# A change to a kernel

A Trainium2 kernel in raw Bass. Each change is traced through the code before it is run; then its result is given, and at the end why.

## The inputs

From the reference program:

~~~python
kernel_name = 'mk_decoder_postln_d2_seqx_r2_49fa31'
~~~

The reference program's inputs, by name, type and shape:

~~~text
x: float32 [2, 2048, 512]
ctx_1024: float32 [2, 77, 512]
L0_attn_A: float32 [512, 16, 16]
L0_attn_Bp: float32 [512, 16]
L0_attn_Cp: float32 [512, 16]
L0_attn_Dp: float32 [512]
L0_attn_Wg: float32 [512, 512]
L0_attn_bg: float32 [512]
L0_attn_gamma: float32 [512]
L0_attn_beta: float32 [512]
L0_xattn_Wk: float32 [512, 512]
L0_xattn_Wv: float32 [512, 512]
L0_xattn_bv: float32 [512]
L0_xattn_Wq: float32 [512, 512]
L0_xattn_bq: float32 [512]
L0_xattn_Wo: float32 [512, 512]
L0_xattn_bo: float32 [512]
L0_ffn_w_gate: float32 [1536, 512]
L0_ffn_w_up: float32 [1536, 512]
L0_ffn_w_down: float32 [512, 1536]
L1_attn_in_proj_w: float32 [2048, 512]
L1_attn_conv_w: float32 [1024, 1, 4]
L1_attn_conv_b: float32 [1024]
L1_attn_x_proj_w: float32 [33, 1024]
L1_attn_dt_proj_w: float32 [1024, 1]
L1_attn_dt_proj_b: float32 [1024]
L1_attn_A_log: float32 [16]
L1_attn_D: float32 [1024]
L1_attn_out_proj_w: float32 [512, 1024]
L1_attn_ln_g: float32 [1024]
L1_attn_ln_b: float32 [1024]
L1_xattn_Wq: float32 [512, 512]
L1_xattn_bq: float32 [512]
L1_xattn_Wk: float32 [512, 512]
L1_xattn_bk: float32 [512]
L1_xattn_Wv: float32 [512, 512]
L1_xattn_bv: float32 [512]
L1_xattn_Wo: float32 [512, 512]
L1_xattn_bo: float32 [512]
L1_ffn_rhs: float32 [512, 512]
~~~

## The kernel

This version passes the check below. Parts that the changes do not touch are left out, as marked.

~~~python
from contextlib import ExitStack
import numpy as np
import concourse.bass as bass
from concourse import mybir
ALU = mybir.AluOpType
ACT = mybir.ActivationFunctionType
AX = mybir.AxisListType
F32 = mybir.dt.float32
BF16 = mybir.dt.bfloat16
B, L, D = 2, 2048, 512
T = B * L
P = 128
KD = D // P
LC = 77
# ... lines 15 to 17 left out
TAU = 16
# ... lines 19 to 35 left out
    def sb(self, name, shape, dt=F32):
        return self.ctx.enter_context(self.nc.sbuf_tensor(f"{self.stage}_{name}", shape, dt))
    def ps(self, name, shape, dt=F32):
        return self.ctx.enter_context(self.nc.psum_tensor(f"{self.stage}_{name}", shape, dt))
# ... lines 40 to 51 left out
        ps = s.ps("ps", [P, 2, KD, NT])
# ... lines 53 to 112 left out
        msk, idn = s.sb("msk", [P, P]), s.sb("idn", [P, P])
        e0s = s.sb("e0s", [P, 1])
        zero = s.sb("zero", [P, KD, TAU])
# ... lines 116 to 123 left out
        cst, zset, seen, out_d, h_tr, h_te = s.sem("cst"), s.sem("zset"), s.sem("seen"), s.sem("out_d"), s.sem("h_tr"), s.sem("h_te")
# ... lines 125 to 240 left out
def ssm_stage(nc, xgp, keep, hp_d, mask, ident, ygp):
    HB = G // GB
    with ExitStack() as ctx:
        s = Scope(nc, ctx, "ssm")
        msk, idn = s.sb("msk", [P, P]), s.sb("idn", [P, P])
# ... lines 246 to 251 left out
        S = s.sb("S", [P, 2, GB, CW])
# ... lines 253 to 255 left out
        cst, toep = s.sem("cst"), s.sem("toep")
# ... lines 257 to 376 left out
        one = s.sb("one", [1, P])
        kp = s.sb("kp", [P, KD, NC])
        vp = s.sb("vp", [P, KD, NC])
        ps = s.ps("ps", [P, 8, 512])
        ld, ones, mm, ev = s.sem("ld"), s.sem("ones"), s.sem("mm"), s.sem("ev")
# ... lines 382 to 442 left out
NU = 4
# ... lines 444 to 446 left out
        self.st = s.sb(name + "_st", [P, NU, parts, 6])
# ... lines 448 to 450 left out
        self.stats, self.seen, self.aggr, self.root, self.rstd = [
            s.sem(f"{name}_{n}") for n in ("stats", "seen", "aggr", "root", "rstd")]
    def mean_rstd(self, nc, dve, i):
        dve.wait_ge(self.stats, 1 + i * NU + NU)
        dve.sem_inc(self.seen)
        for u in range(NU):
            nc.vector.bn_aggr(self.mv[:, u], self.st[:, u]).then_inc(self.aggr, 1)
        dve.wait_ge(self.root, 1 + i + 1)
        nc.vector.reciprocal(self.rs[:], self.sd[:]).then_inc(self.rstd, 1)
        dve.wait_ge(self.rstd, 1 + i + 1)
    def take_root(self, nc, act, i, eps):
        act.wait_ge(self.aggr, 1 + i * NU + NU)
        nc.scalar.activation(self.sd[:], self.mv[:, :, 1], ACT.Sqrt, bias=eps).then_inc(self.root, 1)
    def apply(self, nc, out, src, u):
        return nc.vector.tensor_scalar(out, src, self.mv[:, u, 0:1], self.rs[:, u:u + 1], ALU.subtract, ALU.mult)
def attn0_stage(nc, ygp, x_d, gamma, beta, bo, ident, keep, x2_d, amax_d):
    SC = float(D) ** -0.5
    with ExitStack() as ctx:
        s = Scope(nc, ctx, "at0")
        idn = s.sb("idn", [P, P])
        gm, bt = s.sb("gm", [P, D]), s.sb("bt", [P, D])
        bor = s.sb("bor", [1, D])
        one = s.sb("one", [1, P])
        eps = s.sb("eps", [P, 1])
# ... lines 475 to 478 left out
        xt = s.sb("xt", [P, NU, KD, P])
        pr = s.sb("pr", [P, NU, LC])
        pt = s.sb("pt", [LC, NU, P])
        mx, nm, sm, rp = s.sb("mx", [P, NU]), s.sb("nm", [P, NU]), s.sb("sm", [P, NU]), s.sb("rp", [P, NU])
        am = s.sb("am", [P, T // P])
        big = s.ps("big", [P, NU, D])
# ... lines 485 to 490 left out
        xr = x_d.rearrange("(b j t) d -> b t j d", b=B, t=TAU)
# ... lines 492 to 549 left out
                    nc.tensor.transpose(sml[0:LC, u, P:2 * P], pr[:, u], idn[:]).then_inc(q["ptr"], 1)
# ... lines 551 to 599 left out
                    nc.vector.tensor_reduce(mx[:, u:u + 1], sml[:, u, 0:LC], AX.X, ALU.max).then_inc(q["mxo"], 1)
# ... lines 601 to 606 left out
                    nc.vector.tensor_scalar(pr[:, u], pr[:, u], rp[:, u:u + 1], None, ALU.mult).then_inc(q["prn"], 1)
                for u in range(NU):
                    dve.wait_ge(q["vo"], 1 + i * NU + u + 1)
                    nc.vector.tensor_tensor(x1[:, u], big[:, u], x1[:, u], ALU.add).then_inc(q["res"], 1)
# ... lines 611 to 619 left out
HID = 1536
HB_ = HID // P
MAGIC = 12582912.0
Q16 = 32767.0
TB = 512
def weights_stage(nc, w_up, w_gate, w_down, ident, upT, gateT, downT):
    with ExitStack() as ctx:
        s = Scope(nc, ctx, "wq")
        idn = s.sb("idn", [P, P])
        NB = 2
        w = s.sb("w", [P, NB, HID])
        sc, inv = s.sb("sc", [P, NB, HID // 32]), s.sb("inv", [P, NB, HID // 32])
        ps = s.ps("ps", [P, 4, 512])
        ld = [s.sem("ld0"), s.sem("ld1")]
        idl, mx, sk, iv, t1, t2, t3, tr, ev = [s.sem(n) for n in ("idl", "mx", "sk", "iv", "t1", "t2", "t3", "tr", "ev")]
# ... lines 635 to 692 left out
        self.ld, self.col, self.red, self.chain, self.ok = [s.sem(f"{name}_{n}") for n in ("ld", "col", "red", "chain", "ok")]
# ... lines 694 to 712 left out
def up_gate_stage(nc, scx, x2_d, amx_d, ident, upT, gateT, up_d, gate_d, amu_d, amg_d):
    with ExitStack() as ctx:
        s = Scope(nc, ctx, "ug")
        idn = s.sb("idn", [P, P])
        xs = Scale(s, "xs", T // P, (scx[:, 0:1], scx[:, 1:2]))
        x = s.sb("x", [P, 2, 4, D])
        xt = s.sb("xt", [P, 2, KD, TB])
# ... lines 720 to 723 left out
        ps = s.ps("ps", [P, 6, TB])
        cst, xin, qa, qb, trd, tev, mm, ev, mxd, am_out = [s.sem(n) for n in ("cst", "xin", "qa", "qb", "trd", "tev", "mm", "ev", "mxd", "am_out")]
        st = [s.sem(f"st{n}") for n in range(NO)]
        s.start()
        block = ctx.enter_context(nc.Block())
        NB = T // TB
        M = 2 * HB_
        xr = x2_d.rearrange("(n a p) d -> n p a d", a=4, p=P)
# ... lines 732 to 755 left out
        def _(dve):
            xs.dve_part(nc, dve)
            dve.wait_ge(xs.ok, 2)
            with dve.Fori(0, NB // 2) as i:
# ... lines 760 to 764 left out
                for v in range(2):
                    for m in range(M):
                        n = v * M + m
                        dve.wait_ge(ev, 1 + i * (2 * M) + n + 1)
                        nc.vector.tensor_reduce(am[:, bass.ds(i * 2 + v, 1), m % 2, m // 2], o[:, n % NO], AX.X, ALU.max,
                                                apply_absolute_value=True).then_inc(mxd, 1)
# ... lines 771 to 812 left out
def gate_chain_stage(nc, scx, gate_d, amg_d, g2_d, am2_d):
    NB = 4
    with ExitStack() as ctx:
# ... lines 816 to 820 left out
        seen = s.sem("seen")
        gin, a1, a2, sg, b1, b2, pr, mxd, st = [s.sem(n) for n in ("gin", "a1", "a2", "sg", "b1", "b2", "pr", "mxd", "st")]
# ... lines 823 to 874 left out
def product_stage(nc, scx, g2_d, up_d, am2_d, amu_d, o_d, amo_d):
    NB = 4
    with ExitStack() as ctx:
# ... lines 878 to 884 left out
        seen = s.sem("seen")
        un, gin, zin, a1, a2, b1, b2, pr, mxd, st = [s.sem(n) for n in ("un", "gin", "zin", "a1", "a2", "b1", "b2", "pr", "mxd", "st")]
# ... lines 887 to 935 left out
def down_stage(nc, scx, o_d, amo_d, downT, x2_d, x3_d):
    with ExitStack() as ctx:
# ... lines 938 to 940 left out
        eps = s.sb("eps", [P, 1])
# ... lines 942 to 945 left out
        ps = s.ps("ps", [P, NU, D])
        nn = Norms(s, "nn")
        un, st0, oin, xin, a1, a2, mm, res, yok, st = [s.sem(n) for n in ("un", "set", "oin", "xin", "a1", "a2", "mm", "res", "yok", "st")]
# ... lines 949 to 951 left out
        xr = x2_d.rearrange("(n a p) d -> n p a d", a=NU, p=P)
# ... lines 953 to 1027 left out
def inner_stage(nc, x3_d, ident, win_t, conv_w, conv_b, xp_t, xdt, dtw, dtb, a_log, sel_b, keepA, u_d, z_d, dt_d, w_d, xd_d, viol):
    with ExitStack() as ctx:
        s = Scope(nc, ctx, "in")
        idn = s.sb("idn", [P, P])
# ... lines 1032 to 1039 left out
        xt = s.sb("xt", [P, KD, TB])
# ... lines 1041 to 1053 left out
        ps = s.ps("ps", [P, 4, TB])
# ... lines 1055 to 1062 left out
        NB = T // TB
        xr = x3_d.rearrange("(n a p) d -> n p a d", a=4, p=P)
        NCST = 10
        u_v, dt_v, w_v = [d.rearrange("(c p) t -> p c t", p=P) for d in (u_d, dt_d, w_d)]
        def blocks(eng, front, pair, back):
            front(0, 0)
            with eng.Fori(0, NB // 2 - 1) as j:
                pair(j * 2 + 1, j * 2, 1)
                pair(j * 2 + 2, j * 2 + 1, 0)
            pair(NB - 1, NB - 2, 1)
            back(NB - 1, 1)
        @block.sync
        def _(sp):
            for t, v in ((idn, ident), (win, win_t.rearrange("(k p) e -> p k e", p=P)), (cw, conv_w), (cb, conv_b), (xp, xp_t), (xpd, xdt), (wd, dtw), (bd, dtb), (al, a_log), (sel, sel_b)):
                sp.dma_start(t[:], v).then_inc(q["cst"], 16)
            def load_x(n):
                sp.wait_ge(q["trd"], 1 + n)
                sp.sem_inc(q["sseen"])
                sp.dma_start(x[:], xr[bass.ds(n, 1)].rearrange("n p a d -> (n p) a d")).then_inc(q["xin"], 16)
            def store_z(n, c):
                sp.wait_ge(q["zev"], 1 + n * CB + c + 1)
                sp.sem_inc(q["sseen"])
# ... lines 1085 to 1087 left out
                sp.sem_inc(q["sseen"])
# ... lines 1089 to 1094 left out
                sp.sem_inc(q["sseen"])
                sp.dma_start(dst, src).then_inc(q[st], 16)
            def front(n, v):
                load_x(0)
                load_x(1)
                for c in range(CB):
                    store_z(n, c)
                store_u(n, v)
            def pair(n, m, v):
                if not (isinstance(n, int) and n == NB - 1):
                    load_x(n + 1)
                for c in range(CB):
                    store_z(n, c)
                    if c in (1, 5, 6):
                        store_back(m, {1: "xd", 5: "dt", 6: "w"}[c])
                store_u(n, v)
            def back(m, v):
                for which in ("xd", "dt", "w"):
                    store_back(m, which)
# ... lines 1114 to 1119 left out
        def _(pe):
# ... lines 1121 to 1129 left out
            def project(n, c):
                for h, evs in enumerate((q["xev"], q["zev"])):
                    pe.wait_ge(evs, 1 + n * CB + max(c - 1, 0))
                    for k in range(KD):
                        last = nc.tensor.matmul(ps[:, (c % 2) * 2 + h], win[:, k, h * DI + c * P:h * DI + (c + 1) * P], xt[:, k], start=(k == 0), stop=(k == KD - 1))
                    last.then_inc(q["mm"], 1)
# ... lines 1136 to 1148 left out
            def front(n, v):
                transposes(n)
                for c in range(CB):
                    project(n, c)
            def pair(n, m, v):
                transposes(n)
                for c in range(CB):
                    project(n, c)
                    if c == 0:
                        dt_b_c(m, 1 - v)
                    if c == 1:
                        sum_b(m)
            def back(m, v):
                dt_b_c(m, v)
                sum_b(m)
            blocks(pe, front, pair, back)
        @block.scalar
        def _(act):
# ... lines 1167 to 1197 left out
            def exps(m):
                for c in range(CB):
                    act.wait_ge(q["nv"], 1 + m * CB + c + 1)
                    nc.scalar.activation(R[:, c], R[:, c], ACT.Exp).then_inc(q["eok"], 1)
# ... lines 1202 to 1215 left out
            def front(n, v):
                copy_xt(n)
                for c in range(CB):
                    copies(n, c)
                    if c:
                        silu_u(n, None, v, c - 1)
                silu_u(n, None, v, CB - 1)
            def pair(n, m, v):
                copy_xt(n)
                for c in range(CB):
                    copies(n, c)
                    if c:
                        silu_u(n, m, v, c - 1)
                    if c in (1, 2, 4, 6):
                        {1: b_c, 2: exps, 4: logs, 6: slows}[c](m)
                silu_u(n, m, v, CB - 1)
                abs_w(m)
            def back(m, v):
                for part in (b_c, exps, logs, slows, abs_w):
                    part(m)
# ... lines 1236 to 1250 left out
        def _(dve):
# ... lines 1252 to 1277 left out
                nc.vector.sem_inc(q["seen"])
# ... lines 1279 to 1294 left out
                    nc.vector.tensor_scalar(W[:, c], R[:, c], 1.0, 1.0, ALU.add, ALU.subtract).then_inc(q["w1"], 1)
# ... lines 1296 to 1312 left out
                    nc.vector.sem_inc(q["seen"])
# ... lines 1314 to 1316 left out
            def front(n, v):
                for c in range(CB):
                    conv(n, c)
                halo(n)
            def pair(n, m, v):
                for c in range(CB):
                    conv(n, c)
                    if c in (1, 3, 5):
                        {1: softplus_in, 3: one_plus, 5: dts}[c](m)
                halo(n)
                bounds(m)
            def back(m, v):
                for part in (softplus_in, one_plus, dts, bounds):
                    part(m)
# ... lines 1331 to 1338 left out
SH = NS // 2
EXP_LOW = 2.0611536224385579e-09
def scan_stage(nc, keepA, viol, ident, dt_d, w_d, xd_d, y_d):
    TC = TB
    NCH = T // TC
    U = 2 * CB
    with ExitStack() as ctx:
        s = Scope(nc, ctx, "sc")
        idn = s.sb("idn", [P, P])
# ... lines 1348 to 1351 left out
        X = s.sb("X", [P, 3, SH, TC])
# ... lines 1353 to 1356 left out
        ps = s.ps("ps", [P, CB, TC])
# ... lines 1358 to 1375 left out
                        sp.sem_inc(q["sseen"])
# ... lines 1377 to 1380 left out
                    sp.sem_inc(q["sseen"])
# ... lines 1382 to 1384 left out
        def _(pool):
# ... lines 1386 to 1388 left out
            with pool.Fori(0, NCH) as i:
                for k in range(U):
# ... lines 1391 to 1394 left out
                    nc.gpsimd.tensor_tensor(X[:, slot(k)], Bm[:, h], w[:, k % ND].unsqueeze(1).broadcast_to([P, SH, TC]), ALU.mult).then_inc(q["db"], 1)
        @block.scalar
        def _(act):
            def decay(i, k):
# ... lines 1399 to 1403 left out
                last.then_inc(q["ex"], 1)
            def store(i, c):
                act.wait_ge(q["mm"], 1 + i * U + CB + c + 1 + 3)
                act.wait_ge(yst[c % 2], 1 + i * (CB // 2 * 16) + c // 2 * 16)
                nc.scalar.copy(yo[:, c % 2], ps[:, c]).then_inc(q["yev"], 1)
                act.wait_ge(q["yev"], 1 + i * CB + c + 1 + CB)
                act.dma_start(y_d[c * P:(c + 1) * P, bass.ds(i * TC, TC)], yo[:, c % 2]).then_inc(yst[c % 2], 16)
# ... lines 1411 to 1415 left out
            act.sem_inc(q["ex"], ND)
            act.sem_inc(q["yev"], CB)
# ... lines 1418 to 1431 left out
        def _(pe):
            pe.wait_ge(q["cst"], 17)
            pe.sem_inc(q["mm"], 3)
# ... lines 1435 to 1444 left out
        def _(dve):
            nc.vector.sem_inc(q["hcm"], CB)
            nc.vector.sem_inc(q["sn"], 1)
            nc.vector.tensor_reduce(fl[:], viol[:], AX.X, ALU.max).then_inc(q["f1"], 1)
# ... lines 1449 to 1451 left out
            nc.vector.sem_inc(q["seen"])
            flag = dve.value_load(fi[0:1, 0:1], min_val=0, max_val=1)
            with dve.Fori(0, B) as b:
              nc.vector.memset(hc[:], 0.0).then_inc(q["z0"], 1)
              dve.wait_ge(q["z0"], 1 + b + 1)
              nc.vector.sem_inc(q["seen"])
              with dve.Fori(0, NCH // B) as r:
                i = b * (NCH // B) + r
                for k in range(U):
# ... lines 1461 to 1463 left out
                    dve.wait_ge(q["ex"], 1 + i * U + k + 1 + ND)
                    dve.wait_ge(q["db"], 1 + i * U + k + 1 + ND)
                    nc.vector.sem_inc(q["seen"])
                    with dve.If(flag == 0):
                        nc.vector.tensor_tensor(tmp[:].unsqueeze(2), a[:, :, 0:1], carry, ALU.mult).then_inc(q["fx"], 1)
# ... lines 1469 to 1490 left out
                    nc.vector.tensor_copy(carry, x[:, :, TC - 1:TC]).then_inc(q["sv"], 1)
                    dve.wait_ge(q["sv"], 1 + i * U + k + 1)
                    nc.vector.tensor_tensor(x, x, Cm[:, h], ALU.mult).then_inc(q["hcm"], 1)
def outer_stage(nc, ln_g, ln_b, skip, wout_t, y_d, u_d, z_d, x3_d, x4_d):
    with ExitStack() as ctx:
# ... lines 1496 to 1499 left out
        eps = s.sb("eps", [P, 1])
        y, sq, z = s.sb("y", [P, 2, CB, TB]), s.sb("sq", [P, CB, TB]), s.sb("z", [P, CB, TB])
        u = s.sb("u", [P, CB, TB])
        rt = s.sb("rt", [P, 2, TB])
# ... lines 1504 to 1511 left out
        NB = T // TB
        yv, uv, zv = [d.rearrange("(c p) t -> p c t", p=P) for d in (y_d, u_d, z_d)]
        xr = x3_d.rearrange("(n a p) d -> n p a d", a=NU, p=P)
        xo = x4_d.rearrange("(n a p) d -> n p a d", a=NU, p=P)
        @block.sync
        def _(sp):
            for t, v in ((gc, ln_g), (bc, ln_b), (dc, skip), (wo, wout_t.rearrange("(k p) e -> p k e", p=P))):
                sp.dma_start(t[:], v).then_inc(q["cst"], 16)
            with sp.Fori(0, NB // 2) as i:
                for v in range(2):
                    n = i * 2 + v
                    sp.wait_ge(q["om"], 1 + i * (2 * NU) )
                    sp.sem_inc(q["set"])
# ... lines 1525 to 1531 left out
                    sp.dma_start(x[:], xr[bass.ds(n, 1)].rearrange("n p a d -> (n p) a d")).then_inc(q["xin"], 16)
        @block.gpsimd
        def _(pool):
            nc.gpsimd.memset(mean[:], 1.0 / DI).then_inc(q["cst"], 16)
            nc.gpsimd.memset(eps[:], EPS).then_inc(q["cst"], 16)
# ... lines 1537 to 1543 left out
        def _(pe):
            pe.wait_ge(q["cst"], 1 + 16 * 6)
            def project(n, v):
                for a in range(NU):
                    pe.wait_ge(q["gz"], 1 + n + 1)
                    pe.wait_ge(q["res"], 1 + n * NU)
                    for k in range(CB):
                        last = nc.tensor.matmul(po[:, a], y[:, v, k, a * P:(a + 1) * P], wo[:, k], start=(k == 0), stop=(k == CB - 1))
                    last.then_inc(q["om"], 1)
            with pe.Fori(0, NB // 2) as i:
                for v in range(2):
# ... lines 1555 to 1564 left out
                    project(n, v)
        @block.scalar
        def _(act):
            act.wait_ge(q["cst"], 1 + 16 * 6)
            with act.Fori(0, NB // 2) as i:
                for v in range(2):
# ... lines 1571 to 1576 left out
                    nc.scalar.activation(rt[:, 0], pm[:, 1], ACT.Sqrt, bias=eps[:]).then_inc(q["sd"], 1)
                    act.wait_ge(q["nr"], 1 + n + 1)
                    for c in range(CB):
                        nc.scalar.activation(y[:, v, c], y[:, v, c], ACT.Identity, bias=bc[:, c:c + 1], scale=gc[:, c:c + 1]).then_inc(q["gb"], 1)
                    nn.take_root(nc, act, n, eps[:])
                    act.wait_ge(q["ook"], 1 + n * NU + NU)
                    act.dma_start(xo[bass.ds(n, 1)].rearrange("n p a d -> (n p) a d"), o[:]).then_inc(q["st"], 16)
            act.wait_ge(q["st"], 1 + NB * 16)
        @block.vector
        def _(dve):
            with dve.Fori(0, NB // 2) as i:
                for v in range(2):
                    n = i * 2 + v
                    dve.wait_ge(q["mm"], 1 + n + 1)
                    nc.vector.tensor_tensor(y[:, v], y[:, v], pm[:, 0].unsqueeze(1).broadcast_to([P, CB, TB]), ALU.subtract).then_inc(q["ctr"], 1)
                    dve.wait_ge(q["sd"], 1 + n + 1)
                    nc.vector.reciprocal(rt[:, 1], rt[:, 0]).then_inc(q["rs"], 1)
                    dve.wait_ge(q["rs"], 1 + n + 1)
                    dve.wait_ge(q["ctr"], 1 + n + 1)
                    nc.vector.tensor_tensor(y[:, v], y[:, v], rt[:, 1].unsqueeze(1).broadcast_to([P, CB, TB]), ALU.mult).then_inc(q["nr"], 1)
                    for c in range(CB):
                        dve.wait_ge(q["uin"], 1 + n * 16 + 16)
                        dve.wait_ge(q["gb"], 1 + n * CB + c + 1)
                        nc.vector.scalar_tensor_tensor(out=y[:, v, c], in0=u[:, c], scalar=dc[:, c:c + 1], in1=y[:, v, c], op0=ALU.mult, op1=ALU.add).then_inc(q["du"], 1)
                    for a in range(NU):
                        dve.wait_ge(q["om"], 1 + n * NU + a + 1)
                        dve.wait_ge(q["xin"], 1 + n * 16 + 16)
                        nc.vector.tensor_tensor(x[:, a], po[:, a], x[:, a], ALU.add).then_inc(q["res"], 1)
                    for a in range(NU):
                        dve.wait_ge(q["res"], 1 + n * NU + a + 1)
                        nc.vector.bn_stats(nn.st[:, a, 0], x[:, a]).then_inc(nn.stats, 1)
                    nn.mean_rstd(nc, dve, n)
                    for a in range(NU):
# ... lines 1610 to 1665 stand in the diff
            pe.wait_ge(q["set"], 3)
# ... lines 1667 to 1730 stand in the diff
            act.wait_ge(q["wt"], 1 + KD)
# ... lines 1732 to 1835 stand in the diff
        keep = {"m0": sb("m0", [P, KD, B * LC]), "c0": sb("c0", [1, B * LC]), "vo0": sb("vo0", [LC, B, D]),
                "k1": sb("k1", [P, KD, B * LC]), "v1": sb("v1", [LC, B, D])}
        keepA, viol = sb("A", [P, NS]), sb("viol", [P, 3])
        d = {n: dram(nc, "d_" + n, sh) for n, sh in (
            ("xg", [D, TAU, CW]), ("yg", [D, TAU, CW]), ("hp", [D, 2 * TAU]),
            ("x2", [T, D]), ("amx", [P, T // P]), ("x3", [T, D]), ("x4", [T, D]),
            ("u", [DI, T]), ("z", [DI, T]), ("dt", [DI, T]), ("w", [DI, T]), ("xd", [NX, T]), ("y", [DI, T]))}
        gate_stage(nc, x_t, w["Wg_t"], w["bg"], d["xg"])
        with ExitStack() as ssm:
            kept = {n: ssm.enter_context(nc.sbuf_tensor("ssm_" + n, sh, F32)) for n, sh in (
                ("pw", [P, LV, G, 16]), ("bk", [P, G, 16]), ("ck", [P, G, 16]))}
            powers_stage(nc, w["a_pk"], w["b_pk"], w["c_pk"], w["d_pk"], e0, mask, ident, kept, d["hp"])
            ssm_stage(nc, d["xg"], kept, d["hp"], mask, ident, d["yg"])
        context_stage(nc, ctx_t, w, None, keep, ident)
        attn0_stage(nc, d["yg"], x_d, w["gamma"], w["beta"], w["bo0"], ident, keep, d["x2"], d["amx"])
        ffn_layer(nc, w["w_up"], w["w_gate"], w["w_down"], ident, d["x2"], d["amx"], d["x3"])
        inner_stage(nc, d["x3"], ident, w["win_t"], w["conv_w"], w["conv_b"], w["xp"], w["xp0"], w["dtw"], w["dtb"], w["a_log"], sel,
                    keepA, d["u"], d["z"], d["dt"], d["w"], d["xd"], viol)
        scan_stage(nc, keepA, viol, ident, d["dt"], d["w"], d["xd"], d["y"])
        outer_stage(nc, w["ln_g"], w["ln_b"], w["skip"], w["wout_t"], d["y"], d["u"], d["z"], d["x3"], d["x4"])
        final_stage(nc, d["x4"], ident, w["wq1"], w["bq1"], w["wo1"], w["bo1"], w["rhs_t"], keep, out_d)
def kernel(**inp):
    import concourse.bacc as bacc
    from concourse.bass_utils import run_bass_kernel_spmd
    C = np.ascontiguousarray
    a = {k: np.asarray(v) for k, v in inp.items()}
    L0, X0, F0, L1, X1 = "L0_attn_", "L0_xattn_", "L0_ffn_", "L1_attn_", "L1_xattn_"
    def col(v):
        return C(v.reshape(-1, P).T)
    def rep(v):
        return C(np.broadcast_to(v.reshape(1, -1), (P, v.size)))
# ... lines 1867 to 1869 left out
    d_pk[:, 0, :] = a[L0 + "Dp"].reshape(G, CH).T
# ... lines 1871 to 1878 left out
    arrays = {
        "x_d": C(a["x"].reshape(T, D)), "x_t": C(a["x"].reshape(T, D).T), "ctx_t": C(a["ctx_1024"].reshape(B * LC, D).T),
        "ident": np.eye(P, dtype=np.float32), "mask": mask.reshape(P, P), "e0": e0.reshape(P, 1), "sel": sel,
        "Wg_t": C(a[L0 + "Wg"].T), "bg": col(a[L0 + "bg"]), "a_pk": pk(A),
        "b_pk": C(pk(a[L0 + "Bp"])[:, :, 0]), "c_pk": C(pk(a[L0 + "Cp"])[:, :, 0]), "d_pk": d_pk.reshape(P, G), "gamma": rep(a[L0 + "gamma"]), "beta": rep(a[L0 + "beta"]),
        "wk0_t": C(a[X0 + "Wk"].T), "wq0": C(a[X0 + "Wq"]), "wv0_t": C(a[X0 + "Wv"].T), "wo0_t": C(a[X0 + "Wo"].T),
        "bv0": col(a[X0 + "bv"]), "bq0": col(a[X0 + "bq"]), "bo0": C(a[X0 + "bo"].reshape(1, D)),
# ... lines 1886 to 1896 left out
    out_d = nc.dram_tensor("out", (T, D), F32, kind="ExternalOutput").ap()
# ... lines 1898 to 1900 left out
~~~

## The check

Each version is built for the chip and then run in the instruction-level simulator with its race detector on. The run must end, and the outputs must be finite and agree with the reference within bounds. A version can fail by a data race, a semaphore race, a deadlock, NaN or inf, wrong values, a read of memory that it has not written, or a refusal by the build. The simulator fills memory that was never written with NaN and refuses most reads of bytes that still belong to an earlier tile.

## Change 1, to the kernel above

~~~diff
--- before.py
+++ after.py
@@ -1610,56 +1610,91 @@
                         dve.wait_ge(q["st"], 1 + n * 16)
                         nn.apply(nc, o[:, a], x[:, a], a).then_inc(q["ook"], 1)
 NH, HD = 16, 32
+HB4 = P // HD
 def final_stage(nc, x4_d, ident, wq, bq, wo_, bo, rhs_t, keep, out_d):
     SC = 1.0 / float(np.sqrt(np.float32(HD)))
-    HPB = 4
+    HK = HB4 * LC
     with ExitStack() as ctx:
         s = Scope(nc, ctx, "fi")
         idn = s.sb("idn", [P, P])
         wqs, wos = s.sb("wq", [P, KD, D]), s.sb("wo", [P, KD, D])
         bqs, bor, one, eps = s.sb("bq", [P, KD]), s.sb("bo", [1, D]), s.sb("one", [1, P]), s.sb("eps", [P, 1])
-        rt, rq = s.sb("rt", [P, KD, D]), s.sb("rq", [P, KD, D], BF16)
+        rq = s.sb("rq", [P, KD, D], BF16)
         rs_, ri = s.sb("rs", [P, KD]), s.sb("ri", [P, KD])
         rg = s.sb("rg", [P, D])
         rb = s.sb("rb", [P, P])
-        kc, vc = s.sb("kc", [P, KD, LC]), s.sb("vc", [LC, D])
-        x, xt = s.sb("x", [P, NU, D]), s.sb("xt", [P, KD, TB])
+        kbd = s.sb("kbd", [P, B, KD, HK])
+        vc = s.sb("vc", [LC, D])
+        x, xt = s.sb("x", [P, 2, NU, D]), s.sb("xt", [P, KD, TB])
         qt = s.sb("qt", [P, KD, TB])
         pr = s.sb("pr", [P, 2, NH, LC])
-        pt = s.sb("pt", [LC, 2, NH, P])
+        pt = s.sb("pt", [LC, NH, TB])
         mx, sm, rp = s.sb("mx", [P, 2, NH]), s.sb("sm", [P, 2, NH]), s.sb("rp", [P, 2, NH])
-        at, att = s.sb("at", [P, NU, D]), s.sb("att", [P, NU, KD, P])
+        att = s.sb("att", [P, KD, TB])
+        r5, x5 = s.sb("r5", [P, NU, D]), s.sb("x5", [P, NU, D])
         q5 = s.sb("q5", [P, NU, D])
         qbt = s.sb("qbt", [P, NU, KD, P], BF16)
         ls, li, lm = s.sb("ls", [P, NU]), s.sb("li", [P, NU]), s.sb("lm", [P, NU])
         big = s.ps("big", [P, NU, D])
-        scp = s.ps("scp", [P, NU, D])
+        scp = s.ps("scp", [P, KD, D])
         n5, n6 = Norms(s, "n5"), Norms(s, "n6")
-        names = ("cst", "set", "w1", "w2", "w3", "w4", "w5", "wt", "wte", "xin", "xtr", "xte", "qm", "qe", "sc", "mxo", "sub", "ex", "smo", "rpo", "ptr", "pte", "pv", "ato", "atr", "ate",
-                 "om", "res", "x5", "la", "lb", "lc", "ld", "qa", "qk", "qtr", "qte", "im", "ia", "ib", "ic", "ok", "st", "seen", "kv")
+        names = ("cst", "set", "zero", "keys", "w1", "w2", "w4", "w5", "wt", "wte", "xin", "xtr", "xte", "qm", "qe", "sc", "mxo", "sub", "ex", "smo",
+                 "rpo", "prn", "ptr", "pte", "vals", "pv", "ate", "om", "res", "x5ok", "la", "lb", "lc", "qa", "qk", "qtr", "qte",
+                 "im", "ia", "ib", "ok", "st", "seen", "sseen")
         q = {n: s.sem(n) for n in names}
         s.start()
         block = ctx.enter_context(nc.Block())
         NB = T // TB
+        def batch(n):
+            b = n >> ((L // TB).bit_length() - 1)
+            if not isinstance(n, int):
+                b.max_val = B - 1
+            return bass.ds(b, 1)
         xr = x4_d.rearrange("(n a p) d -> n p a d", a=NU, p=P)
         orr = out_d.rearrange("(n a p) d -> n p a d", a=NU, p=P)
+        def blocks(front, pair, back, eng):
+            front(0, 0)
+            with eng.Fori(0, NB // 2 - 1) as j:
+                pair(j * 2 + 1, j * 2, 1, True)
+                pair(j * 2 + 2, j * 2 + 1, 0, True)
+            pair(NB - 1, NB - 2, 1, False)
+            back(NB - 1, 1)
         @block.sync
         def _(sp):
-            v = lambda a: a.rearrange("(k p) e -> p k e", p=P)
-            for t, d in ((idn, ident), (wqs, v(wq)), (wos, v(wo_)), (bqs, bq), (bor, bo), (rt, v(rhs_t))):
+            w = lambda a: a.rearrange("(k p) e -> p k e", p=P)
+            for t, d in ((idn, ident), (wqs, w(wq)), (wos, w(wo_)), (bqs, bq), (bor, bo), (q5, w(rhs_t))):
                 sp.dma_start(t[:], d).then_inc(q["cst"], 16)
-            with sp.Fori(0, NB) as i:
-                sp.wait_ge(q["x5"], 1 + i * NU)
-                sp.dma_start(x[:], xr[bass.ds(i, 1)].rearrange("n p a d -> (n p) a d")).then_inc(q["xin"], 16)
+            def load_x(n, v):
+                sp.wait_ge(q["xte"], 1 + n * KD)
+                sp.sem_inc(q["sseen"])
+                sp.dma_start(x[:, v], xr[bass.ds(n, 1)].rearrange("n p a d -> (n p) a d")).then_inc(q["xin"], 16)
+            def store(m):
+                sp.wait_ge(q["ok"], 1 + m * NU + NU)
+                sp.sem_inc(q["sseen"])
+                sp.dma_start(orr[bass.ds(m, 1)].rearrange("n p a d -> (n p) a d"), x5[:]).then_inc(q["st"], 16)
+            def front(n, v):
+                load_x(0, 0)
+                load_x(1, 1)
+            def pair(n, m, v, more):
+                if more:
+                    sp.wait_ge(q["res"], 1 + m * NU + NU)
+                    load_x(n + 1, 1 - v)
+                store(m)
+            blocks(front, pair, lambda m, v: store(m), sp)
+            sp.wait_ge(q["st"], 1 + NB * 16)
         @block.gpsimd
         def _(pool):
             nc.gpsimd.memset(one[:], 1.0).then_inc(q["set"], 1)
             nc.gpsimd.memset(eps[:], EPS).then_inc(q["set"], 1)
-            with pool.Fori(0, B) as b:
-                pool.wait_ge(q["pv"], 1 + b * (T // P // B))
+            nc.gpsimd.memset(kbd[:], 0.0).then_inc(q["zero"], 1)
+            def attention(n):
+                pool.wait_ge(q["pv"], 1 + n * KD)
                 pool.sem_inc(q["seen"])
-                nc.gpsimd.tensor_copy(kc[:], keep["k1"][:, :, bass.ds(b * LC, LC)]).then_inc(q["kv"], 1)
-                nc.gpsimd.tensor_copy(vc[:], keep["v1"][:, bass.ds(b, 1)].rearrange("p a d -> p (a d)")).then_inc(q["kv"], 1)
+                nc.gpsimd.tensor_copy(vc[:], keep["v1"][:, batch(n)].rearrange("p a d -> p (a d)")).then_inc(q["vals"], 1)
+                for a in range(NU):
+                    pool.wait_ge(q["rpo"], 1 + n * NU + a + 1)
+                    nc.gpsimd.tensor_tensor(pr[:, a % 2], pr[:, a % 2], rp[:, a % 2].unsqueeze(2).broadcast_to([P, NH, LC]), ALU.mult).then_inc(q["prn"], 1)
+            blocks(lambda n, v: attention(n), lambda n, m, v, more: attention(n), lambda m, v: None, pool)
         @block.tensor
         def _(pe):
             pe.wait_ge(q["cst"], 1 + 16 * 6)
@@ -1667,64 +1702,94 @@
             pe.wait_ge(q["w5"], 2)
             for k in range(KD):
                 for e in range(KD):
-                    nc.tensor.transpose(big[:, k, e * P:(e + 1) * P], rt[:, e, k * P:(k + 1) * P], idn[:])
+                    nc.tensor.transpose(big[:, k, e * P:(e + 1) * P], q5[:, e, k * P:(k + 1) * P], idn[:])
             for e in range(KD):
                 pe.wait_ge(q["w4"], 1 + e + 1)
                 nc.tensor.transpose(scp[:, 0, e * P:(e + 1) * P], rb[:], idn[:]).then_inc(q["wt"], 1)
-            with pe.Fori(0, B) as b:
-              with pe.Fori(0, NB // B) as r:
-                i = b * (NB // B) + r
-                pe.wait_ge(q["xin"], 1 + i * 16 + 16)
-                pe.wait_ge(q["wte"], 3)
-                pe.wait_ge(q["kv"], 1 + b * 2 + 2)
-                pe.wait_ge(q["ia"], 1 + i * NU)
+            pe.wait_ge(q["wte"], 3)
+            pe.wait_ge(q["keys"], 1 + HB4 * B)
+            def queries(n, v):
+                pe.wait_ge(q["xin"], 1 + n * 16 + 16)
+                pe.wait_ge(q["ate"], 1 + n * KD)
                 for k in range(KD):
                     for a in range(NU):
-                        last = nc.tensor.transpose(big[:, k, a * P:(a + 1) * P], x[:, a, k * P:(k + 1) * P], idn[:])
+                        last = nc.tensor.transpose(big[:, k, a * P:(a + 1) * P], x[:, v, a, k * P:(k + 1) * P], idn[:])
                     last.then_inc(q["xtr"], 1)
+                pe.wait_ge(q["xte"], 1 + n * KD + KD)
                 for e in range(KD):
-                    pe.wait_ge(q["xte"], 1 + i * KD + KD)
                     for k in range(KD):
                         last = nc.tensor.matmul(big[:, e], wqs[:, k, e * P:(e + 1) * P], xt[:, k], start=(k == 0), stop=(k == KD - 1))
                     last.then_inc(q["qm"], 1)
-                pe.wait_ge(q["qe"], 1 + i * KD + KD)
+            def scores(n, a):
+                pe.wait_ge(q["qe"], 1 + n * KD + KD)
+                for e in range(KD):
+                    pe.wait_ge(q["sub"], 1 + n * (NU * KD) + max(a * KD - KD + e + 1, 0))
+                    last = nc.tensor.matmul(scp[:, e, 0:HK], qt[:, e, a * P:(a + 1) * P],
+                                            kbd[:, batch(n), e].rearrange("p b k -> p (b k)"), start=True, stop=True)
+                last.then_inc(q["sc"], 1)
+            def turn(n, a, m):
+                pe.wait_ge(q["prn"], 1 + n * NU + a + 1)
+                for j in range(KD):
+                    if a:
+                        pe.wait_ge(q["pte"], 1 + n * (NU * KD) + (a - 1) * KD + j + 1)
+                    elif m is not None:
+                        pe.wait_ge(q["res"], 1 + m * NU + j + 1)
+                    for h in range(HB4):
+                        last = nc.tensor.transpose(big[0:LC, j, h * P:(h + 1) * P], pr[:, a % 2, j * HB4 + h], idn[:])
+                    last.then_inc(q["ptr"], 1)
+            def values(n):
+                pe.wait_ge(q["pte"], 1 + n * (NU * KD) + NU * KD)
+                pe.wait_ge(q["vals"], 1 + n + 1)
+                for h in range(NH):
+                    g = (h % HB4) * HD
+                    last = nc.tensor.matmul(big[g:g + HD, h // HB4], vc[:, h * HD:(h + 1) * HD], pt[:, h], start=True, stop=True)
+                    if h % HB4 == HB4 - 1:
+                        last.then_inc(q["pv"], 1)
+            def project(m):
+                pe.wait_ge(q["ate"], 1 + m * KD + KD)
+                pe.wait_ge(q["ia"], 1 + m * NU)
                 for a in range(NU):
-                    pe.wait_ge(q["ato"], 1 + i * NU + a)
-                    for h in range(NH):
-                        g = (h % 4) * HD
-                        last = nc.tensor.matmul(scp[:, h % 4, (h // 4) * LC:(h // 4 + 1) * LC], qt[g:g + HD, h // 4, a * P:(a + 1) * P],
-                                                kc[g:g + HD, h // 4], start=True, stop=True)
-                    last.then_inc(q["sc"], 1)
-                    pe.wait_ge(q["ex"], 1 + i * NU + a + 1)
-                    for j in range(4):
-                        for h in range(4 * j, 4 * j + 4):
-                            last = nc.tensor.transpose(big[0:LC, j, (h % 4) * P:(h % 4 + 1) * P], pr[:, a % 2, h], idn[:])
-                        last.then_inc(q["ptr"], 1)
-                    pe.wait_ge(q["pte"], 1 + (i * NU + a) * 4 + 4)
-                    for h in range(NH):
-                        last = nc.tensor.matmul(scp[:, 0, h * HD:(h + 1) * HD], pt[:, a % 2, (h % 4) * 4 + h // 4], vc[:, h * HD:(h + 1) * HD], start=True, stop=True)
-                    last.then_inc(q["pv"], 1)
+                    for k in range(KD):
+                        nc.tensor.matmul(big[:, a], att[:, k, a * P:(a + 1) * P], wos[:, k], start=(k == 0), stop=False)
+                    nc.tensor.matmul(big[:, a], one[:], bor[:], start=False, stop=True).then_inc(q["om"], 1)
+            def int8(m):
                 for a in range(NU):
-                    pe.wait_ge(q["ato"], 1 + i * NU + NU)
+                    pe.wait_ge(q["qk"], 1 + m * NU + a + 1)
                     for k in range(KD):
-                        last = nc.tensor.transpose(big[:, a, k * P:(k + 1) * P], at[:, a, k * P:(k + 1) * P], idn[:])
-                    last.then_inc(q["atr"], 1)
-                for a in range(NU):
-                    pe.wait_ge(q["ate"], 1 + i * NU + a + 1)
-                    for k in range(KD):
-                        nc.tensor.matmul(big[:, a], att[:, a, k], wos[:, k], start=(k == 0), stop=False)
-                    nc.tensor.matmul(big[:, a], one[:], bor[:], start=False, stop=True).then_inc(q["om"], 1)
-                for a in range(NU):
-                    pe.wait_ge(q["qk"], 1 + i * NU + a + 1)
-                    for k in range(KD):
-                        last = nc.tensor.transpose(scp[:, a, k * P:(k + 1) * P], q5[:, a, k * P:(k + 1) * P], idn[:])
+                        last = nc.tensor.transpose(big[:, a, k * P:(k + 1) * P], q5[:, a, k * P:(k + 1) * P], idn[:])
                     last.then_inc(q["qtr"], 1)
                 for a in range(NU):
-                    pe.wait_ge(q["qte"], 1 + i * NU + a + 1)
-                    pe.wait_ge(q["res"], 1 + i * NU + NU)
+                    pe.wait_ge(q["qte"], 1 + m * NU + a + 1)
                     for k in range(KD):
                         last = nc.tensor.matmul(big[:, a], qbt[:, a, k], rq[:, k], start=(k == 0), stop=(k == KD - 1))
                     last.then_inc(q["im"], 1)
+            def pair(n, m, v, more):
+                scores(n, 0)
+                if m is not None:
+                    project(m)
+                scores(n, 1)
+                turn(n, 0, m)
+                scores(n, 2)
+                turn(n, 1, m)
+                scores(n, 3)
+                turn(n, 2, m)
+                turn(n, 3, m)
+                values(n)
+                if more:
+                    queries(n + 1, 1 - v)
+                    pe.wait_ge(q["qe"], 1 + n * KD + 2 * KD)
+                else:
+                    pe.wait_ge(q["ate"], 1 + n * KD + KD)
+                if m is not None:
+                    int8(m)
+            def front(n, v):
+                queries(n, v)
+                pair(n, None, v, True)
+            def back(m, v):
+                project(m)
+                pe.wait_ge(q["res"], 1 + m * NU + NU)
+                int8(m)
+            blocks(front, pair, back, pe)
         @block.scalar
         def _(act):
             act.wait_ge(q["set"], 3)
@@ -1732,104 +1797,151 @@
             nc.scalar.copy(rq[:], big[:]).then_inc(q["wte"], 1)
             nc.scalar.copy(rg[:], scp[:, 0]).then_inc(q["wte"], 1)
             act.wait_ge(q["cst"], 1 + 16 * 6)
-            with act.Fori(0, NB) as i:
+            def queries(n):
                 for k in range(KD):
-                    act.wait_ge(q["xtr"], 1 + i * KD + k + 1)
+                    act.wait_ge(q["xtr"], 1 + n * KD + k + 1)
                     nc.scalar.copy(xt[:, k], big[:, k]).then_inc(q["xte"], 1)
                 for e in range(KD):
-                    act.wait_ge(q["qm"], 1 + i * KD + e + 1)
+                    act.wait_ge(q["qm"], 1 + n * KD + e + 1)
                     nc.scalar.activation(qt[:, e], big[:, e], ACT.Identity, bias=bqs[:, e:e + 1]).then_inc(q["qe"], 1)
+            def exps(n, a):
+                act.wait_ge(q["sub"], 1 + n * (NU * KD) + a * KD + KD)
+                nc.scalar.activation(pr[:, a % 2], pr[:, a % 2], ACT.Exp, scale=SC).then_inc(q["ex"], 1)
+            def turned(n, a):
+                act.wait_ge(q["pv"], 1 + n * KD)
+                for j in range(KD):
+                    act.wait_ge(q["ptr"], 1 + n * (NU * KD) + a * KD + j + 1)
+                    nc.scalar.copy(pt[:, j * HB4:(j + 1) * HB4, a * P:(a + 1) * P],
+                                   big[0:LC, j].rearrange("p (h t) -> p h t", t=P)).then_inc(q["pte"], 1)
+            def attended(n):
+                act.wait_ge(q["om"], 1 + n * NU)
+                for e in range(KD):
+                    act.wait_ge(q["pv"], 1 + n * KD + e + 1)
+                    nc.scalar.copy(att[:, e], big[:, e]).then_inc(q["ate"], 1)
+            def integers(m):
+                act.wait_ge(q["im"], 1 + m * NU)
                 for a in range(NU):
-                    act.wait_ge(q["sub"], 1 + i * NU + a + 1)
-                    nc.scalar.activation(pr[:, a % 2], pr[:, a % 2], ACT.Exp, scale=SC).then_inc(q["ex"], 1)
-                    for j in range(4):
-                        act.wait_ge(q["ptr"], 1 + (i * NU + a) * 4 + j + 1)
-                        act.wait_ge(q["pv"], 1 + i * NU + max(a - 1, 0))
-                        nc.scalar.copy(pt[:, a % 2, 4 * j:4 * j + 4].rearrange("p h t -> p (h t)"), big[0:LC, j]).then_inc(q["pte"], 1)
-                for a in range(NU):
-                    act.wait_ge(q["atr"], 1 + i * NU + a + 1)
-                    nc.scalar.copy(att[:, a].rearrange("p k t -> p (k t)"), big[:, a]).then_inc(q["ate"], 1)
-                n5.take_root(nc, act, i, eps[:])
-                for a in range(NU):
-                    act.wait_ge(q["qtr"], 1 + i * NU + a + 1)
-                    act.wait_ge(q["im"], 1 + i * NU)
-                    nc.scalar.copy(qbt[:, a].rearrange("p k t -> p (k t)"), scp[:, a]).then_inc(q["qte"], 1)
-                n6.take_root(nc, act, i, eps[:])
-                act.wait_ge(q["ok"], 1 + i * NU + NU)
-                act.dma_start(orr[bass.ds(i, 1)].rearrange("n p a d -> (n p) a d"), at[:]).then_inc(q["st"], 16)
-            act.wait_ge(q["st"], 1 + NB * 16)
+                    act.wait_ge(q["qtr"], 1 + m * NU + a + 1)
+                    nc.scalar.copy(qbt[:, a].rearrange("p k t -> p (k t)"), big[:, a]).then_inc(q["qte"], 1)
+            def pair(n, m, v, more):
+                exps(n, 0)
+                exps(n, 1)
+                turned(n, 0)
+                exps(n, 2)
+                turned(n, 1)
+                exps(n, 3)
+                turned(n, 2)
+                turned(n, 3)
+                if m is not None:
+                    n5.take_root(nc, act, m, eps[:])
+                attended(n)
+                if more:
+                    queries(n + 1)
+                if m is not None:
+                    integers(m)
+                    n6.take_root(nc, act, m, eps[:])
+            def front(n, v):
+                queries(n)
+                pair(n, None, v, True)
+            def back(m, v):
+                n5.take_root(nc, act, m, eps[:])
+                integers(m)
+                n6.take_root(nc, act, m, eps[:])
+            blocks(front, pair, back, act)
         @block.vector
         def _(dve):
             dve.wait_ge(q["cst"], 1 + 16 * 6)
-            nc.vector.tensor_reduce(rs_[:], rt[:], AX.X, ALU.max, apply_absolute_value=True).then_inc(q["w1"], 1)
+            nc.vector.tensor_reduce(rs_[:], q5[:], AX.X, ALU.max, apply_absolute_value=True).then_inc(q["w1"], 1)
             dve.wait_ge(q["w1"], 2)
             nc.vector.tensor_scalar(rs_[:], rs_[:], 1e-12, 1.0 / 127.0, ALU.max, ALU.mult).then_inc(q["w1"], 1)
             dve.wait_ge(q["w1"], 3)
             nc.vector.reciprocal(ri[:], rs_[:]).then_inc(q["w1"], 1)
             dve.wait_ge(q["w1"], 4)
             for e in range(KD):
-                nc.vector.tensor_scalar(rt[:, e], rt[:, e], ri[:, e:e + 1], MAGIC, ALU.mult, ALU.add).then_inc(q["w2"], 1)
+                nc.vector.tensor_scalar(q5[:, e], q5[:, e], ri[:, e:e + 1], MAGIC, ALU.mult, ALU.add).then_inc(q["w2"], 1)
             dve.wait_ge(q["w2"], 1 + KD)
-            nc.vector.tensor_scalar(rt[:], rt[:], MAGIC, None, ALU.subtract).then_inc(q["w5"], 1)
+            nc.vector.tensor_scalar(q5[:], q5[:], MAGIC, None, ALU.subtract).then_inc(q["w5"], 1)
             for e in range(KD):
                 dve.wait_ge(q["wt"], 1 + e)
                 nc.vector.tensor_copy(rb[:], rs_[:, e:e + 1].broadcast_to([P, P])).then_inc(q["w4"], 1)
+            dve.wait_ge(q["zero"], 2)
+            for g in range(HB4):
+                rows = slice(g * HD, (g + 1) * HD)
+                for b in range(B):
+                    nc.vector.tensor_copy(kbd[rows, b, :, g * LC:(g + 1) * LC], keep["k1"][rows, :, b * LC:(b + 1) * LC]).then_inc(q["keys"], 1)
             dve.wait_ge(q["wte"], 3)
-            with dve.Fori(0, NB) as i:
+            def less_max(n, a):
+                sv = scp[:, :, 0:HK].rearrange("p b (h k) -> p b h k", k=LC)
+                pv = pr[:, a % 2].rearrange("p (b h) k -> p b h k", h=HB4)
+                m4 = mx[:, a % 2].rearrange("p (b h) -> p b h", h=HB4)
+                dve.wait_ge(q["sc"], 1 + n * NU + a + 1)
+                nc.vector.tensor_reduce(m4, sv, AX.X, ALU.max).then_inc(q["mxo"], 1)
+                dve.wait_ge(q["mxo"], 1 + n * NU + a + 1)
+                dve.wait_ge(q["ptr"], 1 + n * (NU * KD) + max(a - 1, 0) * KD)
+                for j in range(KD):
+                    nc.vector.tensor_tensor(pv[:, j], sv[:, j], m4[:, j].unsqueeze(2).broadcast_to([P, HB4, LC]), ALU.subtract).then_inc(q["sub"], 1)
+            def sums(n, a):
+                dve.wait_ge(q["ex"], 1 + n * NU + a + 1)
+                nc.vector.tensor_reduce(sm[:, a % 2], pr[:, a % 2], AX.X, ALU.add).then_inc(q["smo"], 1)
+                dve.wait_ge(q["smo"], 1 + n * NU + a + 1)
+                nc.vector.reciprocal(rp[:, a % 2], sm[:, a % 2]).then_inc(q["rpo"], 1)
+            def residual(m, v):
                 for a in range(NU):
-                    t = i * NU + a
-                    sv = scp[:, :, 0:HPB * LC].rearrange("p b (h k) -> p b h k", k=LC)
-                    pv = pr[:, a % 2].rearrange("p (b h) k -> p b h k", h=HPB)
-                    m4 = mx[:, a % 2].rearrange("p (b h) -> p b h", h=HPB)
-                    dve.wait_ge(q["sc"], 1 + t + 1)
-                    nc.vector.tensor_reduce(m4, sv, AX.X, ALU.max).then_inc(q["mxo"], 1)
-                    dve.wait_ge(q["mxo"], 1 + t + 1)
-                    dve.wait_ge(q["ptr"], 1 + (i * NU + max(a - 1, 0)) * 4)
-                    for j in range(4):
-                        o = nc.vector.tensor_tensor(pv[:, j], sv[:, j], m4[:, j].unsqueeze(2).broadcast_to([P, HPB, LC]), ALU.subtract)
-                    o.then_inc(q["sub"], 1)
-                    dve.wait_ge(q["ex"], 1 + t + 1)
-                    nc.vector.tensor_reduce(sm[:, a % 2], pr[:, a % 2], AX.X, ALU.add).then_inc(q["smo"], 1)
-                    dve.wait_ge(q["smo"], 1 + t + 1)
-                    nc.vector.reciprocal(rp[:, a % 2], sm[:, a % 2]).then_inc(q["rpo"], 1)
-                    dve.wait_ge(q["rpo"], 1 + t + 1)
-                    dve.wait_ge(q["pv"], 1 + t + 1)
-                    dve.wait_ge(q["st"], 1 + i * 16)
-                    nc.vector.tensor_tensor(at[:, a].rearrange("p (s b e) -> p s b e", b=4, e=HD), scp[:, 0].rearrange("p (s b e) -> p s b e", b=4, e=HD),
-                                            rp[:, a % 2].rearrange("p (b s) -> p s b", b=4).unsqueeze(3).broadcast_to([P, 4, 4, HD]), ALU.mult).then_inc(q["ato"], 1)
+                    dve.wait_ge(q["om"], 1 + m * NU + a + 1)
+                    nc.vector.tensor_tensor(r5[:, a], big[:, a], x[:, v, a], ALU.add).then_inc(q["res"], 1)
+            def norm_round(m):
                 for a in range(NU):
-                    dve.wait_ge(q["om"], 1 + i * NU + a + 1)
-                    nc.vector.tensor_tensor(x[:, a], big[:, a], x[:, a], ALU.add).then_inc(q["res"], 1)
+                    dve.wait_ge(q["res"], 1 + m * NU + a + 1)
+                    nc.vector.bn_stats(n5.st[:, a, 0], r5[:, a]).then_inc(n5.stats, 1)
+                n5.mean_rstd(nc, dve, m)
+                dve.wait_ge(q["st"], 1 + m * 16)
                 for a in range(NU):
-                    dve.wait_ge(q["res"], 1 + i * NU + a + 1)
-                    nc.vector.bn_stats(n5.st[:, a, 0], x[:, a]).then_inc(n5.stats, 1)
-                n5.mean_rstd(nc, dve, i)
+                    n5.apply(nc, x5[:, a], r5[:, a], a).then_inc(q["x5ok"], 1)
                 for a in range(NU):
-                    n5.apply(nc, at[:, a], x[:, a], a).then_inc(q["x5"], 1)
+                    dve.wait_ge(q["x5ok"], 1 + m * NU + a + 1)
+                    nc.vector.tensor_reduce(lm[:, a:a + 1], x5[:, a], AX.X, ALU.max, apply_absolute_value=True).then_inc(q["la"], 1)
+                dve.wait_ge(q["la"], 1 + m * NU + NU)
+                nc.vector.tensor_scalar(ls[:], lm[:], 1e-12, 1.0 / 127.0, ALU.max, ALU.mult).then_inc(q["lb"], 1)
+                dve.wait_ge(q["lb"], 1 + m + 1)
+                nc.vector.reciprocal(li[:], ls[:]).then_inc(q["lc"], 1)
+                dve.wait_ge(q["lc"], 1 + m + 1)
                 for a in range(NU):
-                    dve.wait_ge(q["x5"], 1 + i * NU + a + 1)
-                    nc.vector.tensor_reduce(lm[:, a:a + 1], at[:, a], AX.X, ALU.max, apply_absolute_value=True).then_inc(q["la"], 1)
-                dve.wait_ge(q["la"], 1 + i * NU + NU)
-                nc.vector.tensor_scalar(ls[:], lm[:], 1e-12, 1.0 / 127.0, ALU.max, ALU.mult).then_inc(q["lb"], 1)
-                dve.wait_ge(q["lb"], 1 + i + 1)
-                nc.vector.reciprocal(li[:], ls[:]).then_inc(q["lc"], 1)
-                dve.wait_ge(q["lc"], 1 + i + 1)
+                    nc.vector.tensor_scalar(q5[:, a], x5[:, a], li[:, a:a + 1], MAGIC, ALU.mult, ALU.add).then_inc(q["qa"], 1)
                 for a in range(NU):
-                    nc.vector.tensor_scalar(q5[:, a], at[:, a], li[:, a:a + 1], MAGIC, ALU.mult, ALU.add).then_inc(q["qa"], 1)
-                    dve.wait_ge(q["qa"], 1 + i * NU + a + 1)
+                    dve.wait_ge(q["qa"], 1 + m * NU + a + 1)
                     nc.vector.tensor_scalar(q5[:, a], q5[:, a], MAGIC, None, ALU.subtract).then_inc(q["qk"], 1)
+            def finish(m):
                 for a in range(NU):
-                    dve.wait_ge(q["im"], 1 + i * NU + a + 1)
+                    dve.wait_ge(q["im"], 1 + m * NU + a + 1)
                     nc.vector.scalar_tensor_tensor(out=q5[:, a], in0=big[:, a], scalar=ls[:, a:a + 1], in1=rg[:], op0=ALU.mult, op1=ALU.mult).then_inc(q["ia"], 1)
                 for a in range(NU):
-                    dve.wait_ge(q["ia"], 1 + i * NU + a + 1)
-                    nc.vector.tensor_tensor(q5[:, a], q5[:, a], at[:, a], ALU.add).then_inc(q["ib"], 1)
+                    dve.wait_ge(q["ia"], 1 + m * NU + a + 1)
+                    nc.vector.tensor_tensor(q5[:, a], q5[:, a], x5[:, a], ALU.add).then_inc(q["ib"], 1)
                 for a in range(NU):
-                    dve.wait_ge(q["ib"], 1 + i * NU + a + 1)
+                    dve.wait_ge(q["ib"], 1 + m * NU + a + 1)
                     nc.vector.bn_stats(n6.st[:, a, 0], q5[:, a]).then_inc(n6.stats, 1)
-                n6.mean_rstd(nc, dve, i)
+                n6.mean_rstd(nc, dve, m)
                 for a in range(NU):
-                    n6.apply(nc, at[:, a], q5[:, a], a).then_inc(q["ok"], 1)
+                    n6.apply(nc, x5[:, a], q5[:, a], a).then_inc(q["ok"], 1)
+            def pair(n, m, v, more):
+                less_max(n, 0)
+                if m is not None:
+                    residual(m, 1 - v)
+                less_max(n, 1)
+                sums(n, 0)
+                less_max(n, 2)
+                sums(n, 1)
+                less_max(n, 3)
+                sums(n, 2)
+                sums(n, 3)
+                if m is not None:
+                    norm_round(m)
+                    finish(m)
+            def back(m, v):
+                residual(m, v)
+                norm_round(m)
+                finish(m)
+            blocks(lambda n, v: pair(n, None, v, True), pair, back, dve)
 def build(nc, x_d, x_t, ctx_t, w, ident, mask, e0, sel, out_d):
     with ExitStack() as ctx:
         sb = lambda n, sh: ctx.enter_context(nc.sbuf_tensor("keep_" + n, sh, F32))
~~~

### Trace

1. Hunks, in order.
- Allocations: `rt`, `kc`, `at` go; `kbd` [P,2,4,308], `x` with two slots, `pt` [77,16,512], `att` [P,4,512], `r5`, `x5` come; new semaphores, `batch`, `blocks`.
- SP: `rhs_t` lands in `q5`; `load_x` and `store` are pipelined (`xte`, `res`, `ok`, `st`).
- Pool: zeroes `kbd`, copies `vc`, scales `pr` by `rp` (`vals`, `prn`).
- PE: scores against `kbd` in `scp`; `turn`, `values`, `project`, `int8` share the four banks of `big`.
- ACT and DVE: split into parts on the same schedule; DVE fills `kbd`.

2. Schedule. NB = 8, every wait is 1 plus a count. The calls are front(0,0), then (n,m,v) = (1,0,1), (2,1,0) … (6,5,0), then (7,6,1,False), back(7,1). `batch` shifts by 2: blocks 0 to 3 give 0, blocks 4 to 7 give 1.

3. Space. Per partition: `pt` 32768, `x` 16384, `kbd` and `pr` 9856 each, eight tiles of 8192 (`wq`, `wo`, `xt`, `qt`, `att`, `r5`, `x5`, `q5`) 65536, `rq` and `qbt` 8192, the rest about 8500, `keep` about 13800. Near 165,000 bytes, well below 208 KiB. PSUM stays 4 + 4 banks.

4. Head layout. Did the index swap `(h % 4) * 4 + h // 4` have to survive? `kbd[rows, b, :, g*LC:(g+1)*LC]` takes partitions 32g to 32g+31 of `k1`, zeros elsewhere, so bank e, columns 77g onward, holds head 4e+g. `pr` index (b h) is then the head itself; `turn` reads `j * HB4 + h`, `turned` writes `pt[:, j*4:(j+1)*4, a*P:…]`. `values` puts head h at partitions (h%4)·32 of bank h//4, which is feature 128·(h//4)+32·(h%4): the layout `att[:, k]` needs against `wos[:, k]`. Normalising before the product replaces the old multiply after it. The values agree.

5. First writers. `kbd`: memset, `zero` ≥ 2, eight copies, PE waits `keys` ≥ 9. `q5`: DMA, `cst` ≥ 97. Its first overwrite in `norm_round(0)` follows `dve.wait_ge(q["wte"], 3)`, behind ACT's `wt` ≥ 5, which rides on transposes issued after the `q5` transposes; the Trainium skill, "PSUM — Partial Sum Buffer", states that matmuls start and complete in program order. `vc`: `vals` ≥ n+2 before `values(n)`.

6. `scp`. Can `scores(n,a)` overwrite a bank DVE still reads? For n=0: a=0 waits `sub` ≥ 1 for all e (e+1−4 ≤ 0); a=1 waits 2,3,4,5, one per bank; a=3 waits 10 to 13; n=1, a=0 waits 17, all of block 0. The four-bank reduce precedes the subtractions through `mxo`. PE on bank e and DVE on bank e+1 touch different banks.

7. `big`, writer by writer.
- `queries(n+1)` waits `ate` ≥ 1+4(n+1): `attended(n)` has emptied it. Its matmuls wait for all four `xte`.
- `int8(m)` follows `qe` ≥ 1+4n+8 (n=1: 13, blocks 0 to 2); in the last pair `ate` ≥ 33; in `back` `res` ≥ 33. Matmuls on bank a wait `qte` a.
- `project(m)` waits `ia` ≥ 1+4m, the reads of `finish(m−1)`; for m=0 the `qe` ≥ 9 wait at the end of `front` covers it.
- `turn(n,0,m)` waits `res` per bank; in `front`, `qe` ≥ 5 from `scores`. Later turns wait `pte` of (a−1, j).
- `values` waits `pte` ≥ 1+16n+16, and `pv` per bank releases ACT.
Every handover has its line.

8. Four `start=True` matmuls in one bank of `values`: do they disturb each other? The same skill page says the cleared region is bank × quadrants written and that different column tiles may use one bank together. Each is a single matmul on its own quadrant, N = 512 fills one bank. The Trainium skill, "TensorE: Matmul & The Clock Gate", allows output starts 0/32/64/96. K = 77 starts at partition 0.

9. `pr`, `rp`, `sm`, `mx` slots. `less_max(n,a)` waits `ptr` ≥ 1+16n+4·max(a−1,0): for n=0, a=2 that is 5 (turn 0 has read slot 0), a=3 gives 9, and n=1, a=0 or 1 gives 17. That wait lies behind `prn`, hence behind Pool's read of `rp` and the reciprocal's read of `sm`. Pool's write follows `rpo`, behind `smo` and `ex`. `mx` is rewritten after `sc`, behind the earlier `sub` counts.

10. Other reuse. `pt` and `vc` wait `pv` ≥ 1+4n. `att` waits `om` ≥ 1+4n. `qt` and `xt` are rewritten after `qm`/`xtr` of block n+1, issued after their PE readers. `qbt` waits `im` ≥ 1+4m. `x`: pair (1,0,1) loads block 2 into slot 0 after `res` ≥ 5; `residual(0, 0)` and `queries(2, 0)` name that slot; `back` reads slot 1, block 7's. `x5` waits `st` ≥ 1+16m, which also lies behind `ok` of m−1, so `n6.apply`'s reads of `q5`, `mv`, `rs` are over. `r5` and `n5.mv` reuse sits behind `x5ok`; `ls`, `li` behind `ia`, `qa`.

11. DMA semaphores. Can two loads fill `xin` together? `load_x(n+1)` waits `xte` ≥ 1+4(n+1), reached only after PE saw `xin` ≥ 17+16n. `store(m)` waits `ok` of m, behind DVE's `st` ≥ 1+16m. One DMA in flight on each; the last wait is `st` ≥ 129, eight stores.

12. Cycles, pair (1,0,1). PE: scores 0, project(0) (`ate` ≥ 5 from `front`), scores 1. DVE: less_max 0, residual, less_max 1, sums 0 (ACT exps 0). Pool gives `prn`; turn 0 proceeds; scores 2 needs only `sub` of a=1. less_max 2 needs turn 0, less_max 3 needs turn 1, each issued earlier on PE. ACT after turned 3 takes root n5(0); DVE reaches `norm_round(0)` after sums 3, which needs exps 3 only. `queries(2)` needs the load, which needs `res` ≥ 5 and `xte` ≥ 9, both met. `int8(0)` has `qk`; `integers(0)` follows ACT's `queries(2)`; `finish(0)` then feeds root n6(0). `store(m−1)` is issued one pair before its `st` wait. The last pair and `back` drop only the `queries` leg. No wait lacks its increments.

13. Operands. Pool touches SBUF alone (`pr`, `rp`, `vc`, `kbd`, `one`, `eps`, `keep["v1"]`). DVE reads at most one PSUM tensor per instruction. The `kbd` copies have one input, starting at the output's partition. The moving operand `kbd[:, batch(n), e]` has a register offset, and `b.max_val` is set by hand; on how the builder treats either, the Trainium skill does not say. `Scope.start` and part of `Norms` are left out.

14. Weighing. No fault follows from the printed lines. The riskiest new access is `project(m)` writing `big` while DVE may still read the int8 result, closed by `pe.wait_ge(q["ia"], 1 + m * NU)`; next is `turn` over the projection, closed by the per-bank `res` wait. What remains open is a build refusal over the register-offset operand or the 32-column fp32 matmuls. The version is expected to pass.

Verdict before the run: it passes the check (chance of passing: 70 in 100).

### Result

The version passed the check.

## Why change 1 passed

A near version failed with a data race:

~~~text
RaceCondition: Serialization hazard (Pool instruction with Q7 core 0 reading SBUF partitions 32-47 then Pool instruction with Q7 core 2 reading SBUF partitions 32-47): the earlier instruction is Pool instruction #799 and engine Pool is only synchronized with Pool instructions through #795 when the current instruction issues; two Q7 cores both reading, or both writing, the same 16 SBUF partitions at the same time can corrupt data and hang the Pool engine (seen on trn2 hardware). Make the Pool engine wait for the earlier instruction's completion before it issues the current one.
Earlier instruction:
[cut]
~~~

From that version to this one:

~~~diff
--- before.py
+++ after.py
@@ -1688,9 +1688,4 @@
             nc.gpsimd.memset(eps[:], EPS).then_inc(q["set"], 1)
             nc.gpsimd.memset(kbd[:], 0.0).then_inc(q["zero"], 1)
-            pool.wait_ge(q["zero"], 2)
-            for g in range(HB4):
-                rows = slice(g * HD, (g + 1) * HD)
-                for b in range(B):
-                    nc.gpsimd.tensor_copy(kbd[rows, b, :, g * LC:(g + 1) * LC], keep["k1"][rows, :, b * LC:(b + 1) * LC]).then_inc(q["keys"], 1)
             def attention(n):
                 pool.wait_ge(q["pv"], 1 + n * KD)
@@ -1870,4 +1865,9 @@
                 dve.wait_ge(q["wt"], 1 + e)
                 nc.vector.tensor_copy(rb[:], rs_[:, e:e + 1].broadcast_to([P, P])).then_inc(q["w4"], 1)
+            dve.wait_ge(q["zero"], 2)
+            for g in range(HB4):
+                rows = slice(g * HD, (g + 1) * HD)
+                for b in range(B):
+                    nc.vector.tensor_copy(kbd[rows, b, :, g * LC:(g + 1) * LC], keep["k1"][rows, :, b * LC:(b + 1) * LC]).then_inc(q["keys"], 1)
             dve.wait_ge(q["wte"], 3)
             def less_max(n, a):
~~~

The eight copies that fill `kbd` are the exposed place. They start at partitions 0, 32, 64 and 96 (`rows = slice(g * HD, (g + 1) * HD)`). In the near version they ran as `nc.gpsimd.tensor_copy` with only `pool.wait_ge(q["zero"], 2)` in front and no wait on their completion after them. The message names a Pool instruction in which Q7 core 0 reads partitions 32-47, then one in which core 2 reads them. The first is likely a copy with g = 1 (rows 32 to 63 of `keep["k1"]`); the second is likely the `vc` copy, which reads `keep["v1"]` from partition 0 and whose wait `pv` ≥ 1 likely holds from the start.

The deciding rule comes from the message: two Q7 cores reading, or writing, the same 16 partitions at once need a completion wait. The Trainium skill, "GPSIMD Engine Reference", says consecutive Pool instructions are no barrier between cores, but it names only a read after another core's write.

This version issues the copies as `nc.vector.tensor_copy` behind `dve.wait_ge(q["zero"], 2)`, and PE waits `keys` ≥ 9. Every remaining Pool operand in `final_stage` starts at partition 0. A run on the chip: not run.

The trace in hindsight. One clause is found false: step 12 says that the last pair and `back` drop only the `queries` leg. That holds for the last pair, but `back` also drops the scores, the turns and the values; the waits that it keeps still have their increments, so the verdict does not change. Steps 7 and 12 decided it: each handover of `big` had its wait and no cycle formed. Step 5 closed the `kbd` fill (`zero` ≥ 2, `keys` ≥ 9), but no step tested neighbouring Pool instructions against the Q7 core hazard; step 13 checked only that Pool stays in SBUF. The counts in steps 2, 5 to 7 and 9 to 12 rested on the left-out `Scope.start` setting semaphores to 1. Step 3's `keep` figure follows from printed shapes, except for `NS` in `keepA`, whose definition is left out. The result settles, for the build and the simulator, the register-offset operand, `b.max_val` and the 32-column matmuls.

To carry over. When a change puts copies that start at partition 32, 64 or 96 on the Pool queue, check for a completion wait before the next Pool instruction that touches the same 16 partitions from another start partition; by the message, read against read counts too.
